# A change to a kernel

A Trainium2 kernel in raw Bass. Each change is traced through the code before it is run; then its result is given, and at the end why.

## The inputs

The reference program's inputs, by name, type and shape:

~~~text
x: float32 [100000, 64]
src: int32 [50000]
dst: int32 [50000]
edge_attr_32: float32 [50000, 32]
L0_gnn_u: float32 [16, 1]
L0_gnn_W1: float32 [97, 128]
L0_gnn_b1: float32 [128]
L0_gnn_W2: float32 [128, 64]
L0_gnn_b2: float32 [64]
L1_gnn_W: float32 [64, 64]
L1_gnn_b: float32 [64]
~~~

## The kernel

This version passes the check below. Parts that the changes do not touch are left out, as marked.

~~~python
from contextlib import ExitStack
import numpy as np
import concourse.bass as bass
from concourse import mybir
ALU = mybir.AluOpType
ACT = mybir.ActivationFunctionType
AX_X = mybir.AxisListType.X
F32 = mybir.dt.float32
I32 = mybir.dt.int32
P = 128
NODES, FEAT = 100000, 64
EDGES, EFEAT = 50000, 32
HID = 128
EPS = 1e-5
FLT_MAX = float(np.finfo(np.float32).max)
COLS = 512
LEVELS = 16
ROW_LEVELS = 9
EDGE_PARTS = 125
EDGE_COLS = EDGES // EDGE_PARTS
PAIR_COLS = EDGE_COLS // 2
HALF = NODES // 2
CODE0 = 30 * 256
SIGN_CODE = 65536
PAIR_BITS = 15
PAD = 2.0 ** 120
SKIP = 262144.0
TILES = COLS // P
GROUPS = 98
PER = 2
STEPS = GROUPS // PER
CHUNKS = GROUPS * TILES
STEP_CHUNKS = PER * TILES
PAIR_ROW = 2 * (EFEAT + 2)
HALF_ROW = EFEAT + 2
TROWS = 16
TILE = P * TROWS
N_PAD = STEPS * TILE
LAST = NODES - (STEPS - 1) * TILE
LAST_PARTS = LAST // TROWS
LN_ROWS = STEP_CHUNKS + TROWS
assert N_PAD >= NODES and LAST_PARTS * TROWS == LAST and GROUPS * COLS >= EDGES
C0_EARLY = 29
def gnn_kernel(nc, x, src, dst, edge_attr, u, W1, b1, W2, b2, W, b, out):
    edge_pairs = nc.dram_tensor("edge_pairs", (EDGES // 2, PAIR_ROW), F32, kind="Internal").ap()
    node_rows = nc.dram_tensor("node_rows", (N_PAD, 2, FEAT), F32, kind="Internal").ap()
    x1_table = nc.dram_tensor("x1_table", (N_PAD, FEAT), F32, kind="Internal").ap()
    g_table = nc.dram_tensor("g_table", (N_PAD, FEAT), F32, kind="Internal").ap()
    words = nc.dram_tensor("words", (P * COLS + 2,), F32, kind="Internal").ap()
    flags = nc.dram_tensor("flags", (3, P * COLS), F32, kind="Internal").ap()
    node_halves = node_rows.rearrange("n t f -> (n t) f")
    node_pairs = node_rows.rearrange("n t f -> n (t f)")
    with ExitStack() as ctx:
        def sb(name, shape, dt=F32):
            return ctx.enter_context(nc.sbuf_tensor(name, shape, dt))
        def ps(name, shape):
            return ctx.enter_context(nc.psum_tensor(name, shape, F32))
        def sem(name):
            return ctx.enter_context(nc.semaphore(name))
        src_i = sb("src_i", [P, EDGE_COLS], I32)
        dst_i = sb("dst_i", [P, EDGE_COLS], I32)
        src_f = sb("src_f", [P, EDGE_COLS])
        high = sb("high", [P, EDGE_COLS])
        code_i = sb("code_i", [P, EDGE_COLS], I32)
        code_s = sb("code_s", [P, EDGE_COLS], I32)
        pair_i = sb("pair_i", [P, EDGE_COLS], I32)
        pair_tile = sb("pair_tile", [P, PAIR_COLS, 2, HALF_ROW])
        K = [sb(f"K{n}", [P, COLS]) for n in range(2)]
        KT = [sb(f"KT{n}", [P, COLS]) for n in range(2)]
# ... lines 70 to 74 left out
        ident = sb("ident", [P, P])
        prev = sb("prev", [P, COLS])
        nxt = sb("nxt", [P, COLS])
        code_here = sb("code_here", [P, COLS], I32)
# ... lines 79 to 83 left out
        floor_f = sb("floor_f", [P, COLS])
        pair_f = sb("pair_f", [P, COLS])
        twin = sb("twin", [P, COLS])
        upper = sb("upper", [P, COLS])
        node = sb("node", [P, COLS])
        skip = sb("skip", [P, COLS])
        row_f = sb("row_f", [P, COLS])
        sentinel = sb("sentinel", [1, 1])
        one = sb("one", [P, 1])
        count = sb("count", [P, COLS])
        whole = sb("whole", [P, 1])
        row_ends = sb("row_ends", [1, 2 * P])
        row_counts = sb("row_counts", [1, P + 1])
        carry = sb("carry", [P, 1])
        inverse = sb("inverse", [P, COLS])
        pair_idx = sb("pair_idx", [P, GROUPS, TILES], I32)
        row_idx = sb("row_idx", [P, GROUPS, TILES], I32)
        g_idx = sb("g_idx", [P, GROUPS, TILES], I32)
# ... lines 102 to 115 left out
        eps = sb("eps", [P, 1])
# ... lines 117 to 143 left out
        gz = sb("gz", [P, STEP_CHUNKS, FEAT])
        gr = sb("gr", [P, STEP_CHUNKS, FEAT])
        gsum = sb("gsum", [P, STEP_CHUNKS])
        gmean = sb("gmean", [P, STEP_CHUNKS])
        spare = pair_tile[:].rearrange("p q t w -> p (q t w)")
        def carve(k):
            return spare[:, k * TROWS * FEAT:(k + 1) * TROWS * FEAT].rearrange("p (c f) -> p c f", f=FEAT)
        in_x1, in_g, z, zsq, z_out = ([carve(2 * k), carve(2 * k + 1)] for k in range(5))
        zvar = [sb(f"zvar{n}", [P, TROWS]) for n in range(2)]
        zstd = [sb(f"zstd{n}", [P, TROWS]) for n in range(2)]
        zrstd = [sb(f"zrstd{n}", [P, TROWS]) for n in range(2)]
        p_turn = [ps(f"p_turn{n}", [P, COLS]) for n in range(2)]
        p_feat = [ps(f"p_feat{n}", [FEAT, COLS]) for n in range(PER)]
        p_hid = [ps(f"p_hid{n}", [HID, COLS]) for n in range(PER)]
        p_rows_banks = ps("p_rows", [P, PER * COLS])
        p_rows = p_rows_banks[:].rearrange("p (n t f) -> p n t f", n=PER, f=FEAT)[:, :, 0:TILES, :]
        pool_stands, pe_stands, dve_stands = sem("pool_stands"), sem("pe_stands"), sem("dve_stands")
        src_in, dst_in, attr_in = sem("src_in"), sem("dst_in"), sem("attr_in")
        weights_in = sem("weights_in")
        ident_zero, ident_done = sem("ident_zero"), sem("ident_done")
        pair_iota, part_iota = sem("pair_iota"), sem("part_iota")
# ... lines 165 to 170 left out
        sorting = sem("sorting")
# ... lines 172 to 175 left out
        pairs_known = sem("pairs_known")
        counts_local, counts_turned, rows_counted, carry_turned, inverse_ready = (
            sem("counts_local"), sem("counts_turned"), sem("rows_counted"), sem("carry_turned"), sem("inverse_ready"))
        tables = sem("tables")
        c0_out = [sem(f"c0_out{n}") for n in range(2)]
        g0_out, x_out = sem("g0_out"), [sem(f"x_out{n}") for n in range(2)]
        in_idx = [sem(f"in_idx{n}") for n in range(PER)]
# ... lines 183 to 199 left out
        x1_ready, x1_out = sem("x1_ready"), sem("x1_out")
        x1_turned, aggr_ready, g_psum = sem("x1_turned"), sem("aggr_ready"), sem("g_psum")
        gz_ready, gr_ready, gsum_ready, gmean_ready, g_ready = sem("gz_ready"), sem("gr_ready"), sem("gsum_ready"), sem("gmean_ready"), sem("g_ready")
        z_in = [sem(f"z_in{n}") for n in range(2)]
        z_added, z_squared, zvar_ready, zstd_ready, zrstd_ready, z_done = sem("z_added"), sem("z_squared"), sem("zvar_ready"), sem("zstd_ready"), sem("zrstd_ready"), sem("z_done")
        out_done = [sem(f"out_done{n}") for n in range(2)]
        block = ctx.enter_context(nc.Block())
        def group_of(s, n):
            g = s * PER + n
            return bass.ds(g, 1) if not isinstance(g, int) else slice(g, g + 1)
        def tile_rows(t, parts=P):
            r = t * TILE
            return slice(r, r + parts * TROWS) if isinstance(t, int) else bass.ds(r, parts * TROWS)
        @block.sync
        def _(sp):
            sp.dma_start(src_i[0:EDGE_PARTS, :], src.rearrange("(p c) -> p c", p=EDGE_PARTS)).then_inc(src_in, 16)
            sp.dma_start(w1_u[:], W1[3 * EFEAT, :].rearrange("(h a) -> h a", a=1)).then_inc(weights_in, 16)
# ... lines 217 to 231 left out
            def first_delta(t, n):
                sp.dma_start(node_rows[tile_rows(t), 1, :].rearrange("(p c) f -> p c f", p=P),
                             c0_tile[:]).then_inc(c0_out[n], 16)
# ... lines 235 to 244 left out
            def load_flags(target, row, s, n, ready):
                at = (s * PER + n) * COLS
                cols = slice(at, at + COLS) if isinstance(at, int) else bass.ds(at, COLS)
                sp.dma_start(target, flags[row, cols].partition_broadcast(target.shape[0])).then_inc(ready[n], 16)
            def load_idx(slot, table, s, n, ready):
                sp.dma_start(slot[n][:], table[:, group_of(s, n), :].rearrange("p a t -> p (a t)")).then_inc(ready[n], 16)
# ... lines 251 to 292 left out
            def l1_load(s):
                if not (isinstance(s, int) and s == 0):
                    sp.wait_ge(l1_gathered, s * 16 * STEP_CHUNKS)
                for n in range(PER):
                    load_idx(idx_in, dst_idx, s, n, l1_in_idx)
                if not (isinstance(s, int) and s == 0):
                    sp.wait_ge(y_ready, s)
                sp.dma_start(near[:, STEP_CHUNKS:, :, :],
                             node_rows[tile_rows(s)].rearrange("(p c) t f -> p c t f", p=P)).then_inc(tile_in, 16)
            def l1_keep(s):
                sp.wait_ge(x1_ready, (s + 1) * 2)
                sp.dma_start(x1_table[tile_rows(s), :].rearrange("(p c) f -> p c f", p=P),
                             x1[:, STEP_CHUNKS:, :]).then_inc(x1_out, 16)
            def l1_flags(s):
                for n in range(PER):
                    if not (isinstance(s, int) and s == 0):
                        sp.wait_ge(aggr_ready, (s - 1) * PER + n + 1)
                    load_flags(same_b[n][:], 0, s, n, l1_flags_in)
            def l1_out(s):
                if not (isinstance(s, int) and s == 0):
                    sp.wait_ge(l1_scattered, s * 16 * STEP_CHUNKS)
                for n in range(PER):
                    load_idx(idx_out, g_idx, s, n, l1_out_idx)
            sp.wait_ge(averaged, GROUPS)
            l1_load(0)
            l1_flags(0)
            l1_out(0)
# ... lines 320 to 323 left out
            l1_keep(1)
            l1_flags(2)
            with sp.Fori(2, STEPS - 1) as s:
                l1_load(s + 1)
                l1_keep(s)
                l1_flags(s + 1)
                l1_out(s - 1)
            l1_keep(STEPS - 1)
            l1_out(STEPS - 2)
            l1_out(STEPS - 1)
            sp.wait_ge(l1_scattered, 16 * STEP_CHUNKS * STEPS)
            sp.wait_ge(x1_out, 16 * STEPS)
            def load_tile(t, n):
                sp.dma_start(in_x1[n], x1_table[tile_rows(t), :].rearrange("(p c) f -> p c f", p=P)).then_inc(z_in[n], 16)
                sp.dma_start(in_g[n], g_table[tile_rows(t), :].rearrange("(p c) f -> p c f", p=P)).then_inc(z_in[n], 16)
            load_tile(0, 0)
            load_tile(1, 1)
            with sp.Fori(1, STEPS // 2) as i:
                for n in range(2):
                    sp.wait_ge(z_added, (i - 1) * 2 + n + 1)
                    load_tile(i * 2 + n, n)
            sp.wait_ge(z_added, STEPS - 2)
            load_tile(STEPS - 1, 0)
        @block.gpsimd
        def _(pool):
            pool.iota(pair_i[:], pattern=[[1, PAIR_COLS], [0, 2]], base=0,
# ... lines 350 to 355 left out
            def gather(n, target, table, top, ready):
                pool.sem_inc(pool_stands, 1)
                for t in range(TILES):
                    pool.indirect_dma_start(out=target(t), out_offset=None, in_=table,
                                            in_offset=bass.IndirectOffsetOnAxis(ap=idx_in[n][:, t:t + 1], axis=0),
                                            bounds_check=top, oob_is_err=False).then_inc(ready, 16)
            def scatter(n, source, table, top, ready):
                pool.sem_inc(pool_stands, 1)
                for t in range(TILES):
                    pool.indirect_dma_start(out=table, in_=source(t), in_offset=None,
                                            out_offset=bass.IndirectOffsetOnAxis(ap=idx_out[n][:, t:t + 1], axis=0),
                                            bounds_check=top, oob_is_err=False).then_inc(ready, 16)
            def l0_gather(s, first=False):
                for n in range(PER):
                    pool.wait_ge(in_idx[n], (s + 1) * 16)
                    if not first:
                        pool.wait_ge(attrs_turned, (s - 1) * PER + n + 1)
                        pool.wait_ge(dst_kept, (s - 1) * PER + n + 1)
                    gather(n, lambda t, n=n: pairs[n][:, t, :], edge_pairs, EDGES // 2 - 1, gathered[n])
            def l0_scatter(s):
                for n in range(PER):
                    pool.wait_ge(out_idx[n], (s + 1) * 16)
                    pool.wait_ge(delta_ready, s * PER + n + 1)
                    scatter(n, lambda t, n=n: delta[n][:, t, :], node_halves, 2 * N_PAD - 1, scattered[n])
# ... lines 380 to 392 left out
            def l1_gather(s, first=False):
                if not first:
                    pool.wait_ge(y_ready, s)
                for n in range(PER):
                    pool.wait_ge(l1_in_idx[n], (s + 1) * 16)
                    gather(n, lambda t, n=n: near[:, n * TILES + t, :, :].rearrange("p t f -> p (t f)"),
                           node_pairs, N_PAD - 1, l1_gathered)
            def l1_scatter(s):
                pool.wait_ge(g_ready, s + 1)
                for n in range(PER):
                    pool.wait_ge(l1_out_idx[n], (s + 1) * 16)
                    scatter(n, lambda t, n=n: delta[n][:, t, :], g_table, N_PAD - 1, l1_scattered)
# ... lines 405 to 413 left out
        def _(act):
# ... lines 415 to 435 left out
            def keep_table(n, to):
                act.wait_ge(idx_turned, n + 1)
                turned_v = p_turn[n % 2][:].rearrange("p (t g) -> p g t", t=TILES)
                act.activation(to[:], turned_v[:, 0:GROUPS, :], ACT.Copy).then_inc(idx_kept, 1)
# ... lines 440 to 447 left out
            def l0_hidden(s, first=False):
                for n in range(PER):
                    act.wait_ge(hid_psum, s * PER + n + 1)
                    if not first:
                        act.wait_ge(delta_psum, (s - 1) * PER + n + 1)
                    act.activation(hidden[n][:], p_hid[n][:], ACT.Relu, bias=c1[:, 0:1]).then_inc(hid_ready, 1)
                act.dma_start(g_table[tile_rows(s), :].rearrange("(p c) f -> p c f", p=P), g0_tile[:]).then_inc(g0_out, 16)
# ... lines 455 to 459 left out
            def l1_square(s):
                act.wait_ge(yc_ready, s + 1)
                act.activation(ysq[:], yc[:], ACT.Square).then_inc(ysq_ready, 1)
            def l1_deviation(s):
                act.wait_ge(yvar_ready, s + 1)
                act.activation(ystd[:], yvar[:], ACT.Sqrt, bias=eps[:, 0:1], scale=1.0 / FEAT).then_inc(ystd_ready, 1)
            l1_square(0)
            l1_deviation(0)
            with act.Fori(1, STEPS) as s:
                l1_square(s)
                act.wait_ge(gz_ready, s)
                act.activation(gr[:], gz[:], ACT.Relu).then_inc(gr_ready, 1)
                l1_deviation(s)
            act.wait_ge(gz_ready, STEPS)
            act.activation(gr[:], gz[:], ACT.Relu).then_inc(gr_ready, 1)
            def square(t, n):
                act.wait_ge(z_added, t + 1)
                act.activation(zsq[n], z[n], ACT.Square).then_inc(z_squared, 1)
            def deviation(t, n):
                act.wait_ge(zvar_ready, t + 1)
                act.activation(zstd[n][:], zvar[n][:], ACT.Sqrt, bias=eps[:, 0:1], scale=1.0 / FEAT).then_inc(zstd_ready, 1)
            def store(t, n, parts=P):
                act.wait_ge(z_done, t + 1)
                act.dma_start(out[tile_rows(t, parts), :].rearrange("(p c) f -> p c f", p=parts),
                              z_out[n][0:parts]).then_inc(out_done[n], 16)
            square(0, 0)
            square(1, 1)
            deviation(0, 0)
            with act.Fori(1, STEPS // 2) as i:
                for n in range(2):
                    square(i * 2 + n, n)
                    deviation(i * 2 + n - 1, 1 - n)
                    store(i * 2 + n - 2, n)
            t = STEPS - 1
            square(t, 0)
            deviation(t - 1, 1)
            store(t - 2, 0)
            deviation(t, 0)
            store(t - 1, 1)
            store(t, 0, LAST_PARTS)
            act.wait_ge(out_done[0], 16 * (STEPS // 2 + 1))
            act.wait_ge(out_done[1], 16 * (STEPS // 2))
        @block.tensor
        def _(pe):
            pe.wait_ge(c1_relu_ready, 1)
# ... lines 505 to 526 left out
                ins.then_inc(idx_turned, 1)
            pe.wait_ge(counts_local, 1)
            pe.transpose(p_hid[1][0:1, 0:P], count[:, COLS - 1:COLS], ident[:])
            pe.transpose(p_hid[1][0:1, P:2 * P], whole[:], ident[:]).then_inc(counts_turned, 1)
            pe.wait_ge(rows_counted, 1)
            pe.transpose(p_hid[1][:, 2 * P:2 * P + 1], row_counts[0:1, 0:P], ident[0:1, 0:1]).then_inc(carry_turned, 1)
            def l0_turn(s, n, first=False):
                pe.wait_ge(edge_picked, s * PER + n + 1)
                if not first:
                    pe.wait_ge(maxed, (s - 1) * PER + n + 1)
                for t in range(TILES):
                    ins = pe.transpose(p_feat[n][0:EFEAT, t * P:(t + 1) * P], pairs[n][:, t, 0:EFEAT], ident[:])
                ins.then_inc(attrs_turned, 1)
            def l0_mlp_in(s, n, first=False):
                pe.wait_ge(averaged, s * PER + n + 1)
                if not first:
                    pe.wait_ge(hid_ready, (s - 1) * PER + n + 1)
                pe.matmul(p_hid[n][:], w1[:], feats[n][:], start=True, stop=True).then_inc(hid_psum, 1)
# ... lines 545 to 552 left out
            def l0_pe(s, first=False):
                l0_turn(s, 0, first)
                l0_mlp_in(s, 0, first)
                l0_turn(s, 1, first)
                l0_mlp_out(s, 0, first)
                l0_mlp_in(s, 1, first)
                l0_mlp_out(s, 1, first)
# ... lines 560 to 587 left out
        def _(dve):
            steps = [0]
            def link(ins):
                steps[0] += 1
                ins.then_inc(sorting, 1)
                dve.wait_ge(sorting, steps[0])
            def mark(ins):
                steps[0] += 1
                ins.then_inc(sorting, 1)
# ... lines 597 to 603 left out
            q = slice(0, EDGE_PARTS)
            dve.wait_ge(src_in, 16)
            link(dve.tensor_copy(src_f[q, :], src_i[q, :]))
            link(dve.tensor_scalar(high[q, :], src_f[q, :], float(HALF), float(SIGN_CODE - HALF), ALU.is_ge, ALU.mult))
            link(dve.scalar_tensor_tensor(out=code_i[q, :], in0=src_f[q, :], scalar=float(CODE0), in1=high[q, :],
                                          op0=ALU.add, op1=ALU.add))
            link(dve.tensor_scalar(code_s[q, :], code_i[q, :], PAIR_BITS, None, ALU.logical_shift_left))
            dve.wait_ge(pair_iota, 1)
# ... lines 612 to 664 left out
            link(dve.tensor_scalar(code_here[:], here[:].bitcast(I32), PAIR_BITS, None, ALU.logical_shift_right))
            link(dve.tensor_scalar(pair_bits[:], here[:].bitcast(I32), 2 ** PAIR_BITS - 1, None, ALU.bitwise_and))
            dve.tensor_copy(pair_f[:], pair_bits[:]).then_inc(pairs_known, 1)
            link(dve.tensor_scalar(upper[:], code_here[:], float(SIGN_CODE), float(HALF - SIGN_CODE), ALU.is_ge, ALU.mult))
            link(dve.scalar_tensor_tensor(out=node[:], in0=code_here[:], scalar=float(-CODE0), in1=upper[:],
                                          op0=ALU.add, op1=ALU.add))
            dve.wait_ge(near_words, 32)
            mark(dve.tensor_scalar(code_prev[:], prev[:].bitcast(I32), PAIR_BITS, None, ALU.logical_shift_right))
            link(dve.tensor_scalar(code_next[:], nxt[:].bitcast(I32), PAIR_BITS, None, ALU.logical_shift_right))
# ... lines 674 to 678 left out
            link(dve.tensor_scalar(skip[:], ends[:], SKIP, 1.0, ALU.mult, ALU.add))
            dve.scalar_tensor_tensor(out=row_f[:], in0=node[:], scalar=2.0, in1=skip[:],
                                     op0=ALU.mult, op1=ALU.add).then_inc(tables, 1)
            ones = one[:, 0:1].broadcast_to([P, COLS])
            mark(dve.tensor_tensor_scan(count[:], same[:], ones, 0.0, ALU.mult, ALU.add))
            dve.tensor_reduce(whole[:], same[:], AX_X, ALU.min).then_inc(counts_local, 1)
            dve.wait_ge(counts_turned, 1)
            link(dve.tensor_copy(row_ends[:], p_hid[1][0:1, 0:2 * P]))
            dve.tensor_tensor_scan(row_counts[:, 1:P + 1], row_ends[:, P:2 * P], row_ends[:, 0:P], 0.0,
                                   ALU.mult, ALU.add).then_inc(rows_counted, 1)
            dve.wait_ge(carry_turned, 1)
            link(dve.tensor_copy(carry[:], p_hid[1][:, 2 * P:2 * P + 1]))
            link(dve.tensor_tensor_scan(count[:], same[:], ones, carry[:, 0:1], ALU.mult, ALU.add))
            dve.reciprocal(inverse[:], count[:]).then_inc(inverse_ready, 1)
            def l0_pick(s, n):
                g = s * PER + n
                at = group_of(s, n)
                dve.wait_ge(gathered[n], (s + 1) * 16 * TILES)
                dve.tensor_tensor(wrong[n][:], pairs[n][:, :, EFEAT + 1], node_at[:, at, :].rearrange("p a t -> p (a t)"),
                                  ALU.not_equal).then_inc(edge_known, 1)
                dve.wait_ge(edge_known, g + 1)
                dve.tensor_tensor(odd[n][:], wrong[n][:], twin_at[:, at, :].rearrange("p a t -> p (a t)"),
                                  ALU.max).then_inc(edge_odd, 1)
                dve.wait_ge(edge_odd, g + 1)
                dve.sem_inc(dve_stands, 1)
                dve.copy_predicated(out=pairs[n][:, :, 0:HALF_ROW], mask=odd[n][:].unsqueeze(2).broadcast_to([P, TILES, HALF_ROW]),
                                    data=pairs[n][:, :, HALF_ROW:PAIR_ROW]).then_inc(edge_picked, 1)
                dve.wait_ge(edge_picked, g + 1)
                dve.tensor_copy(dst_idx[:, at, :].rearrange("p a t -> p (a t)"), pairs[n][:, :, EFEAT]).then_inc(dst_kept, 1)
# ... lines 708 to 722 left out
            def l0_delta(s, n, first=False):
                dve.wait_ge(delta_psum, s * PER + n + 1)
                if not first:
                    dve.wait_ge(scattered[n], s * 16 * TILES)
                dve.tensor_tensor(delta[n][:], p_rows[:, n, :, :],
                                  b2_b[:].unsqueeze(1).broadcast_to([P, TILES, FEAT]), ALU.add).then_inc(delta_ready, 1)
            def l0_dve(s, first=False):
                for n in range(PER):
                    l0_pick(s, n)
                    l0_scan(s, n, first)
                for n in range(PER):
                    l0_delta(s, n, first)
# ... lines 735 to 739 left out
            inv = 1.0 / FEAT
            def rows_b(a, rows=LN_ROWS):
                return a[:].unsqueeze(2).broadcast_to([P, rows, FEAT])
            def l1_norm(s, first=False):
                dve.wait_ge(l1_gathered, (s + 1) * 16 * STEP_CHUNKS)
                dve.wait_ge(tile_in, (s + 1) * 16)
                dve.tensor_tensor(y[:], near[:, :, 0, :], near[:, :, 1, :], ALU.add).then_inc(y_ready, 1)
                dve.wait_ge(y_ready, s + 1)
                dve.tensor_reduce(ysum[:], y[:], AX_X, ALU.add).then_inc(ysum_ready, 1)
                dve.wait_ge(ysum_ready, s + 1)
                dve.tensor_scalar(ymean[:], ysum[:], inv, None, ALU.mult).then_inc(ymean_ready, 1)
                dve.wait_ge(ymean_ready, s + 1)
                dve.tensor_tensor(yc[:], y[:], rows_b(ymean), ALU.subtract).then_inc(yc_ready, 1)
            def l1_scale(s, first=False):
                dve.wait_ge(ysq_ready, s + 1)
                dve.tensor_reduce(yvar[:], ysq[:], AX_X, ALU.add).then_inc(yvar_ready, 1)
                dve.wait_ge(ystd_ready, s + 1)
                dve.reciprocal(yrstd[:], ystd[:]).then_inc(yrstd_ready, 1)
                dve.wait_ge(yrstd_ready, s + 1)
                if not first:
                    dve.wait_ge(x1_turned, s * PER)
                    dve.wait_ge(x1_out, s * 16)
                for rows in (slice(0, STEP_CHUNKS), slice(STEP_CHUNKS, LN_ROWS)):
                    n_rows = rows.stop - rows.start
                    dve.tensor_tensor(x1[:, rows, :], yc[:, rows, :],
                                      yrstd[:, rows].unsqueeze(2).broadcast_to([P, n_rows, FEAT]), ALU.mult).then_inc(x1_ready, 1)
            def l1_sum(s, first=False):
                for n in range(PER):
                    g = s * PER + n
                    dve.wait_ge(x1_turned, g + 1)
                    dve.wait_ge(l1_flags_in[n], (s + 1) * 16)
                    if not first:
                        dve.wait_ge(g_psum, (s - 1) * PER + n + 1)
                    if not (first and n == 0):
                        dve.wait_ge(aggr_ready, g)
                    dve.tensor_tensor_scan(aggr[n][:], same_b[n][:], p_feat[n][:], aggr[1 - n][:, COLS - 1:COLS],
                                           ALU.mult, ALU.add).then_inc(aggr_ready, 1)
            def l1_bias(s):
                dve.wait_ge(g_psum, (s + 1) * PER)
                dve.tensor_tensor(gz[:].rearrange("p (n t) f -> p n t f", n=PER), p_rows,
                                  b_b[:].unsqueeze(1).unsqueeze(1).broadcast_to([P, PER, TILES, FEAT]),
                                  ALU.add).then_inc(gz_ready, 1)
            def l1_centre(s, first=False):
                dve.wait_ge(gr_ready, s + 1)
                dve.tensor_reduce(gsum[:], gr[:], AX_X, ALU.add).then_inc(gsum_ready, 1)
                dve.wait_ge(gsum_ready, s + 1)
                dve.tensor_scalar(gmean[:], gsum[:], inv, None, ALU.mult).then_inc(gmean_ready, 1)
                dve.wait_ge(gmean_ready, s + 1)
                if not first:
                    dve.wait_ge(l1_scattered, s * 16 * STEP_CHUNKS)
                for n in range(PER):
                    ins = dve.tensor_tensor(delta[n][:], gr[:, n * TILES:(n + 1) * TILES, :],
                                            gmean[:, n * TILES:(n + 1) * TILES].unsqueeze(2).broadcast_to([P, TILES, FEAT]),
                                            ALU.subtract)
                ins.then_inc(g_ready, 1)
            for n in range(PER):
                dve.wait_ge(scattered[n], 16 * TILES * STEPS)
            l1_norm(0)
            l1_scale(0, first=True)
            l1_sum(0, first=True)
            l1_norm(1)
            l1_bias(0)
            l1_scale(1)
            l1_sum(1)
            l1_centre(0, first=True)
            with dve.Fori(2, STEPS) as s:
                l1_norm(s)
                l1_bias(s - 1)
                l1_scale(s)
                l1_sum(s)
                l1_centre(s - 1)
            l1_bias(STEPS - 1)
            l1_centre(STEPS - 1)
            def add(t, n, first=False):
                dve.wait_ge(z_in[n], (t // 2 + 1) * 32 if isinstance(t, int) else (t + (2 - n)) * 16)
                dve.tensor_tensor(z[n], in_x1[n], in_g[n], ALU.add).then_inc(z_added, 1)
            def variance(t, n):
                dve.wait_ge(z_squared, t + 1)
                dve.tensor_reduce(zvar[n][:], zsq[n], AX_X, ALU.add).then_inc(zvar_ready, 1)
                dve.wait_ge(zstd_ready, t + 1)
                dve.reciprocal(zrstd[n][:], zstd[n][:]).then_inc(zrstd_ready, 1)
                dve.wait_ge(zrstd_ready, t + 1)
            def scale(t, n, first=False):
                if not first:
                    dve.wait_ge(out_done[n], (t // 2) * 16 if isinstance(t, int) else (t - n) * 8)
                dve.tensor_tensor(z_out[n], z[n], rows_b(zrstd[n], TROWS), ALU.mult).then_inc(z_done, 1)
            add(0, 0)
            add(1, 1)
            variance(0, 0)
            scale(0, 0, first=True)
            dve.wait_ge(z_done, 1)
            add(2, 0)
            variance(1, 1)
            scale(1, 1, first=True)
            dve.wait_ge(z_done, 2)
            add(3, 1)
            variance(2, 0)
            scale(2, 0)
            with dve.Fori(2, STEPS // 2) as i:
                for n in range(2):
                    dve.wait_ge(z_done, i * 2 + n - 1)
                    dve.wait_ge(z_in[n], (i + 1) * 32)
                    dve.tensor_tensor(z[n], in_x1[n], in_g[n], ALU.add).then_inc(z_added, 1)
                    variance(i * 2 + n - 1, 1 - n)
                    dve.wait_ge(out_done[1 - n], (i - 1 + n) * 16)
                    dve.tensor_tensor(z_out[1 - n], z[1 - n], rows_b(zrstd[1 - n], TROWS), ALU.mult).then_inc(z_done, 1)
            dve.wait_ge(z_done, STEPS - 2)
            add(STEPS - 1, 0)
            variance(STEPS - 2, 1)
            scale(STEPS - 2, 1)
            variance(STEPS - 1, 0)
            scale(STEPS - 1, 0)
_INS = ["x", "src", "dst", "edge_attr_32", "L0_gnn_u", "L0_gnn_W1", "L0_gnn_b1", "L0_gnn_W2", "L0_gnn_b2", "L1_gnn_W", "L1_gnn_b"]
def kernel(**inputs):
    import numpy as _np
    import concourse.bacc as _bacc
    from concourse import mybir as _mybir
    from concourse.bass_utils import run_bass_kernel_spmd as _run
    nc = _bacc.Bacc("TRN2", target_bir_lowering=False, num_devices=1)
    arrays, args = {}, []
    for name in _INS:
        a = _np.ascontiguousarray(inputs[name])
        arrays[f"in_{name}"] = a
        args.append(nc.dram_tensor(f"in_{name}", a.shape, _mybir.dt.from_np(a.dtype), kind="ExternalInput").ap())
    args.append(nc.dram_tensor("out_0", (NODES, FEAT), F32, kind="ExternalOutput").ap())
    gnn_kernel(nc, *args)
    r = _run(nc, [arrays], core_ids=[0])
    return r.results[0]["out_0"]
~~~

## The check

Each version is built for the chip and then run in the instruction-level simulator with its race detector on. The run must end, and the outputs must be finite and agree with the reference within bounds. A version can fail by a data race, a semaphore race, a deadlock, NaN or inf, wrong values, a read of memory that it has not written, or a refusal by the build. The simulator fills memory that was never written with NaN and refuses most reads of bytes that still belong to an earlier tile. The race detector takes semaphore waits and drains, with what follows from them, as order. Queue order serves between TensorE's matmuls and transposes, except in the row-tile case below; on another engine it does not order a compute instruction's write after an earlier compute instruction's read, whatever the distance. It also counts as data races, when nothing orders them, two engines on one PSUM bank and 32-partition quadrant, reads included; two matmuls from different row tiles of one tiling mode into one bank and quadrant; and two Pool instructions in which different Q7 cores both read or both write the same 16 partitions, the cores being counted from each operand's start partition. A wait on an engine's compute instruction covers its earlier compute instructions. Most reads of SBUF or PSUM bytes last written under another tensor's name are refused, padding included.

## Change 1, to the kernel above

~~~diff
--- before.py
+++ after.py
@@ -40,6 +40,10 @@
 LAST_PARTS = LAST // TROWS
 LN_ROWS = STEP_CHUNKS + TROWS
 assert N_PAD >= NODES and LAST_PARTS * TROWS == LAST and GROUPS * COLS >= EDGES
+NO_TILE = 64
+SETTLE = 2
+TILE_BITS = TILE.bit_length() - 1
+assert TILE == 1 << TILE_BITS
 C0_EARLY = 29
 def gnn_kernel(nc, x, src, dst, edge_attr, u, W1, b1, W2, b2, W, b, out):
     edge_pairs = nc.dram_tensor("edge_pairs", (EDGES // 2, PAIR_ROW), F32, kind="Internal").ap()
@@ -60,7 +64,8 @@
         src_i = sb("src_i", [P, EDGE_COLS], I32)
         dst_i = sb("dst_i", [P, EDGE_COLS], I32)
         src_f = sb("src_f", [P, EDGE_COLS])
-        high = sb("high", [P, EDGE_COLS])
+        low = sb("low", [P, EDGE_COLS])
+        far = sb("far", [P, EDGE_COLS])
         code_i = sb("code_i", [P, EDGE_COLS], I32)
         code_s = sb("code_s", [P, EDGE_COLS], I32)
         pair_i = sb("pair_i", [P, EDGE_COLS], I32)
@@ -84,7 +89,9 @@
         floor_f = sb("floor_f", [P, COLS])
         pair_f = sb("pair_f", [P, COLS])
         twin = sb("twin", [P, COLS])
-        upper = sb("upper", [P, COLS])
+        lower = sb("lower", [P, COLS])
+        off = sb("off", [P, COLS])
+        back2 = sb("back2", [P, COLS])
         node = sb("node", [P, COLS])
         skip = sb("skip", [P, COLS])
         row_f = sb("row_f", [P, COLS])
@@ -95,6 +102,12 @@
         row_ends = sb("row_ends", [1, 2 * P])
         row_counts = sb("row_counts", [1, P + 1])
         carry = sb("carry", [P, 1])
+        row_node = sb("row_node", [1, P], I32)
+        row_tile = sb("row_tile", [1, P], I32)
+        settled = sb("settled", [1, STEPS])
+        normed = sb("normed", [1, STEPS + 1])
+        idle = sb("idle", [1, STEPS])
+        plan = sb("plan", [1, STEPS + 1], I32)
         inverse = sb("inverse", [P, COLS])
         pair_idx = sb("pair_idx", [P, GROUPS, TILES], I32)
         row_idx = sb("row_idx", [P, GROUPS, TILES], I32)
@@ -148,16 +161,17 @@
         spare = pair_tile[:].rearrange("p q t w -> p (q t w)")
         def carve(k):
             return spare[:, k * TROWS * FEAT:(k + 1) * TROWS * FEAT].rearrange("p (c f) -> p c f", f=FEAT)
-        in_x1, in_g, z, zsq, z_out = ([carve(2 * k), carve(2 * k + 1)] for k in range(5))
-        zvar = [sb(f"zvar{n}", [P, TROWS]) for n in range(2)]
-        zstd = [sb(f"zstd{n}", [P, TROWS]) for n in range(2)]
-        zrstd = [sb(f"zrstd{n}", [P, TROWS]) for n in range(2)]
+        in_x1, in_g, z, zsq, z_out = (carve(k) for k in range(5))
+        zvar = sb("zvar", [P, TROWS])
+        zstd = sb("zstd", [P, TROWS])
+        zrstd = sb("zrstd", [P, TROWS])
         p_turn = [ps(f"p_turn{n}", [P, COLS]) for n in range(2)]
         p_feat = [ps(f"p_feat{n}", [FEAT, COLS]) for n in range(PER)]
         p_hid = [ps(f"p_hid{n}", [HID, COLS]) for n in range(PER)]
         p_rows_banks = ps("p_rows", [P, PER * COLS])
         p_rows = p_rows_banks[:].rearrange("p (n t f) -> p n t f", n=PER, f=FEAT)[:, :, 0:TILES, :]
         pool_stands, pe_stands, dve_stands = sem("pool_stands"), sem("pe_stands"), sem("dve_stands")
+        sp_stands, act_stands = sem("sp_stands"), sem("act_stands")
         src_in, dst_in, attr_in = sem("src_in"), sem("dst_in"), sem("attr_in")
         weights_in = sem("weights_in")
         ident_zero, ident_done = sem("ident_zero"), sem("ident_done")
@@ -176,6 +190,7 @@
         pairs_known = sem("pairs_known")
         counts_local, counts_turned, rows_counted, carry_turned, inverse_ready = (
             sem("counts_local"), sem("counts_turned"), sem("rows_counted"), sem("carry_turned"), sem("inverse_ready"))
+        plan_ready = sem("plan_ready")
         tables = sem("tables")
         c0_out = [sem(f"c0_out{n}") for n in range(2)]
         g0_out, x_out = sem("g0_out"), [sem(f"x_out{n}") for n in range(2)]
@@ -200,9 +215,10 @@
         x1_ready, x1_out = sem("x1_ready"), sem("x1_out")
         x1_turned, aggr_ready, g_psum = sem("x1_turned"), sem("aggr_ready"), sem("g_psum")
         gz_ready, gr_ready, gsum_ready, gmean_ready, g_ready = sem("gz_ready"), sem("gr_ready"), sem("gsum_ready"), sem("gmean_ready"), sem("g_ready")
-        z_in = [sem(f"z_in{n}") for n in range(2)]
-        z_added, z_squared, zvar_ready, zstd_ready, zrstd_ready, z_done = sem("z_added"), sem("z_squared"), sem("zvar_ready"), sem("zstd_ready"), sem("zrstd_ready"), sem("z_done")
-        out_done = [sem(f"out_done{n}") for n in range(2)]
+        z_in, z_free = sem("z_in"), sem("z_free")
+        z_added, z_squared, zvar_ready, zstd_ready, zrstd_ready, z_done = (
+            sem("z_added"), sem("z_squared"), sem("zvar_ready"), sem("zstd_ready"), sem("zrstd_ready"), sem("z_done"))
+        out_done = sem("out_done")
         block = ctx.enter_context(nc.Block())
         def group_of(s, n):
             g = s * PER + n
@@ -210,6 +226,9 @@
         def tile_rows(t, parts=P):
             r = t * TILE
             return slice(r, r + parts * TROWS) if isinstance(t, int) else bass.ds(r, parts * TROWS)
+        def planned(tile):
+            return nc.s_assert_within(tile, 0, STEPS - 2, skip_runtime_bounds_check_because=
+                                      "plan holds NO_TILE or more where the branch is not taken, else a tile before the last")
         @block.sync
         def _(sp):
             sp.dma_start(src_i[0:EDGE_PARTS, :], src.rearrange("(p c) -> p c", p=EDGE_PARTS)).then_inc(src_in, 16)
@@ -313,6 +332,12 @@
                     sp.wait_ge(l1_scattered, s * 16 * STEP_CHUNKS)
                 for n in range(PER):
                     load_idx(idx_out, g_idx, s, n, l1_out_idx)
+            def norm_load(t):
+                sp.wait_ge(z_added, t + 1)
+                sp.wait_ge(x1_out, (t + 1) * 16)
+                sp.dma_start(in_x1, x1_table[tile_rows(t), :].rearrange("(p c) f -> p c f", p=P)).then_inc(z_in, 16)
+                sp.dma_start(in_g, g_table[tile_rows(t), :].rearrange("(p c) f -> p c f", p=P)).then_inc(z_in, 16)
+            sp.wait_ge(plan_ready, 1)
             sp.wait_ge(averaged, GROUPS)
             l1_load(0)
             l1_flags(0)
@@ -324,26 +349,29 @@
             l1_keep(1)
             l1_flags(2)
             with sp.Fori(2, STEPS - 1) as s:
+                tile = sp.value_load(plan[0:1, bass.ds(s, 1)], min_val=0, max_val=NO_TILE + STEPS)
                 l1_load(s + 1)
+                with sp.If(tile < NO_TILE):
+                    norm_load(planned(tile))
+                with sp.Else():
+                    sp.sem_inc(sp_stands, 1)
                 l1_keep(s)
                 l1_flags(s + 1)
                 l1_out(s - 1)
+            tile = sp.value_load(plan[0:1, STEPS - 1:STEPS], min_val=0, max_val=NO_TILE + STEPS)
+            with sp.If(tile < NO_TILE):
+                norm_load(planned(tile))
+            with sp.Else():
+                sp.sem_inc(sp_stands, 1)
             l1_keep(STEPS - 1)
             l1_out(STEPS - 2)
             l1_out(STEPS - 1)
             sp.wait_ge(l1_scattered, 16 * STEP_CHUNKS * STEPS)
             sp.wait_ge(x1_out, 16 * STEPS)
-            def load_tile(t, n):
-                sp.dma_start(in_x1[n], x1_table[tile_rows(t), :].rearrange("(p c) f -> p c f", p=P)).then_inc(z_in[n], 16)
-                sp.dma_start(in_g[n], g_table[tile_rows(t), :].rearrange("(p c) f -> p c f", p=P)).then_inc(z_in[n], 16)
-            load_tile(0, 0)
-            load_tile(1, 1)
-            with sp.Fori(1, STEPS // 2) as i:
-                for n in range(2):
-                    sp.wait_ge(z_added, (i - 1) * 2 + n + 1)
-                    load_tile(i * 2 + n, n)
-            sp.wait_ge(z_added, STEPS - 2)
-            load_tile(STEPS - 1, 0)
+            done = sp.value_load(plan[0:1, STEPS:STEPS + 1], min_val=0, max_val=STEPS - 2)
+            with sp.Fori(done, STEPS - 1) as t:
+                norm_load(t)
+            norm_load(STEPS - 1)
         @block.gpsimd
         def _(pool):
             pool.iota(pair_i[:], pattern=[[1, PAIR_COLS], [0, 2]], base=0,
@@ -463,42 +491,49 @@
             def l1_deviation(s):
                 act.wait_ge(yvar_ready, s + 1)
                 act.activation(ystd[:], yvar[:], ACT.Sqrt, bias=eps[:, 0:1], scale=1.0 / FEAT).then_inc(ystd_ready, 1)
+            def norm_square(t):
+                act.wait_ge(z_added, t + 2)
+                act.activation(zsq, z, ACT.Square).then_inc(z_squared, 1)
+            def norm_deviation(t):
+                act.wait_ge(zvar_ready, t + 1)
+                act.activation(zstd[:], zvar[:], ACT.Sqrt, bias=eps[:, 0:1], scale=1.0 / FEAT).then_inc(zstd_ready, 1)
+            def norm_store(t, parts=P):
+                act.wait_ge(z_done, t + 1)
+                act.dma_start(out[tile_rows(t, parts), :].rearrange("(p c) f -> p c f", p=parts),
+                              z_out[0:parts]).then_inc(out_done, 16)
+                act.wait_ge(out_done, (t + 1) * 16)
+                act.sem_inc(z_free, 1)
             l1_square(0)
             l1_deviation(0)
-            with act.Fori(1, STEPS) as s:
+            l1_square(1)
+            act.wait_ge(gz_ready, 1)
+            act.activation(gr[:], gz[:], ACT.Relu).then_inc(gr_ready, 1)
+            l1_deviation(1)
+            act.wait_ge(plan_ready, 1)
+            act.sem_inc(z_free, 1)
+            with act.Fori(2, STEPS) as s:
+                tile = act.value_load(plan[0:1, bass.ds(s, 1)], min_val=0, max_val=NO_TILE + STEPS)
                 l1_square(s)
                 act.wait_ge(gz_ready, s)
                 act.activation(gr[:], gz[:], ACT.Relu).then_inc(gr_ready, 1)
                 l1_deviation(s)
+                with act.If(tile < NO_TILE):
+                    tile = planned(tile)
+                    norm_square(tile)
+                    norm_deviation(tile)
+                    norm_store(tile)
+                with act.Else():
+                    act.sem_inc(act_stands, 1)
             act.wait_ge(gz_ready, STEPS)
             act.activation(gr[:], gz[:], ACT.Relu).then_inc(gr_ready, 1)
-            def square(t, n):
-                act.wait_ge(z_added, t + 1)
-                act.activation(zsq[n], z[n], ACT.Square).then_inc(z_squared, 1)
-            def deviation(t, n):
-                act.wait_ge(zvar_ready, t + 1)
-                act.activation(zstd[n][:], zvar[n][:], ACT.Sqrt, bias=eps[:, 0:1], scale=1.0 / FEAT).then_inc(zstd_ready, 1)
-            def store(t, n, parts=P):
-                act.wait_ge(z_done, t + 1)
-                act.dma_start(out[tile_rows(t, parts), :].rearrange("(p c) f -> p c f", p=parts),
-                              z_out[n][0:parts]).then_inc(out_done[n], 16)
-            square(0, 0)
-            square(1, 1)
-            deviation(0, 0)
-            with act.Fori(1, STEPS // 2) as i:
-                for n in range(2):
-                    square(i * 2 + n, n)
-                    deviation(i * 2 + n - 1, 1 - n)
-                    store(i * 2 + n - 2, n)
-            t = STEPS - 1
-            square(t, 0)
-            deviation(t - 1, 1)
-            store(t - 2, 0)
-            deviation(t, 0)
-            store(t - 1, 1)
-            store(t, 0, LAST_PARTS)
-            act.wait_ge(out_done[0], 16 * (STEPS // 2 + 1))
-            act.wait_ge(out_done[1], 16 * (STEPS // 2))
+            done = act.value_load(plan[0:1, STEPS:STEPS + 1], min_val=0, max_val=STEPS - 2)
+            with act.Fori(done, STEPS - 1) as t:
+                norm_square(t)
+                norm_deviation(t)
+                norm_store(t)
+            norm_square(STEPS - 1)
+            norm_deviation(STEPS - 1)
+            norm_store(STEPS - 1, LAST_PARTS)
         @block.tensor
         def _(pe):
             pe.wait_ge(c1_relu_ready, 1)
@@ -527,9 +562,10 @@
                 ins.then_inc(idx_turned, 1)
             pe.wait_ge(counts_local, 1)
             pe.transpose(p_hid[1][0:1, 0:P], count[:, COLS - 1:COLS], ident[:])
-            pe.transpose(p_hid[1][0:1, P:2 * P], whole[:], ident[:]).then_inc(counts_turned, 1)
+            pe.transpose(p_hid[1][0:1, P:2 * P], whole[:], ident[:])
+            pe.transpose(p_hid[1][0:1, 2 * P:3 * P], node[:, 0:1], ident[:]).then_inc(counts_turned, 1)
             pe.wait_ge(rows_counted, 1)
-            pe.transpose(p_hid[1][:, 2 * P:2 * P + 1], row_counts[0:1, 0:P], ident[0:1, 0:1]).then_inc(carry_turned, 1)
+            pe.transpose(p_hid[1][:, 3 * P:3 * P + 1], row_counts[0:1, 0:P], ident[0:1, 0:1]).then_inc(carry_turned, 1)
             def l0_turn(s, n, first=False):
                 pe.wait_ge(edge_picked, s * PER + n + 1)
                 if not first:
@@ -604,8 +640,11 @@
             q = slice(0, EDGE_PARTS)
             dve.wait_ge(src_in, 16)
             link(dve.tensor_copy(src_f[q, :], src_i[q, :]))
-            link(dve.tensor_scalar(high[q, :], src_f[q, :], float(HALF), float(SIGN_CODE - HALF), ALU.is_ge, ALU.mult))
-            link(dve.scalar_tensor_tensor(out=code_i[q, :], in0=src_f[q, :], scalar=float(CODE0), in1=high[q, :],
+            mark(dve.tensor_scalar(low[q, :], src_f[q, :], float(HALF), float(SIGN_CODE), ALU.is_lt, ALU.mult))
+            link(dve.tensor_scalar(far[q, :], src_f[q, :], HALF - 0.5, None, ALU.subtract))
+            link(dve.scalar_tensor_tensor(out=far[q, :], in0=far[q, :], scalar=-1.0, in1=far[q, :],
+                                          op0=ALU.mult, op1=ALU.max))
+            link(dve.scalar_tensor_tensor(out=code_i[q, :], in0=far[q, :], scalar=CODE0 - 0.5, in1=low[q, :],
                                           op0=ALU.add, op1=ALU.add))
             link(dve.tensor_scalar(code_s[q, :], code_i[q, :], PAIR_BITS, None, ALU.logical_shift_left))
             dve.wait_ge(pair_iota, 1)
@@ -665,9 +704,13 @@
             link(dve.tensor_scalar(code_here[:], here[:].bitcast(I32), PAIR_BITS, None, ALU.logical_shift_right))
             link(dve.tensor_scalar(pair_bits[:], here[:].bitcast(I32), 2 ** PAIR_BITS - 1, None, ALU.bitwise_and))
             dve.tensor_copy(pair_f[:], pair_bits[:]).then_inc(pairs_known, 1)
-            link(dve.tensor_scalar(upper[:], code_here[:], float(SIGN_CODE), float(HALF - SIGN_CODE), ALU.is_ge, ALU.mult))
-            link(dve.scalar_tensor_tensor(out=node[:], in0=code_here[:], scalar=float(-CODE0), in1=upper[:],
-                                          op0=ALU.add, op1=ALU.add))
+            link(dve.tensor_scalar(lower[:], code_here[:], float(SIGN_CODE), None, ALU.is_ge))
+            link(dve.scalar_tensor_tensor(out=off[:], in0=lower[:], scalar=float(-SIGN_CODE), in1=code_here[:],
+                                          op0=ALU.mult, op1=ALU.add))
+            link(dve.tensor_scalar(back2[:], off[:], 2.0, 1.0 - 2 * CODE0, ALU.mult, ALU.add))
+            link(dve.tensor_tensor(back2[:], back2[:], lower[:], ALU.mult))
+            link(dve.scalar_tensor_tensor(out=node[:], in0=off[:], scalar=float(HALF - CODE0), in1=back2[:],
+                                          op0=ALU.add, op1=ALU.subtract))
             dve.wait_ge(near_words, 32)
             mark(dve.tensor_scalar(code_prev[:], prev[:].bitcast(I32), PAIR_BITS, None, ALU.logical_shift_right))
             link(dve.tensor_scalar(code_next[:], nxt[:].bitcast(I32), PAIR_BITS, None, ALU.logical_shift_right))
@@ -679,6 +722,8 @@
             link(dve.tensor_scalar(skip[:], ends[:], SKIP, 1.0, ALU.mult, ALU.add))
             dve.scalar_tensor_tensor(out=row_f[:], in0=node[:], scalar=2.0, in1=skip[:],
                                      op0=ALU.mult, op1=ALU.add).then_inc(tables, 1)
+            mark(dve.memset(settled[:], 0.0))
+            mark(dve.memset(normed[:, 0:1], 0.0))
             ones = one[:, 0:1].broadcast_to([P, COLS])
             mark(dve.tensor_tensor_scan(count[:], same[:], ones, 0.0, ALU.mult, ALU.add))
             dve.tensor_reduce(whole[:], same[:], AX_X, ALU.min).then_inc(counts_local, 1)
@@ -686,8 +731,18 @@
             link(dve.tensor_copy(row_ends[:], p_hid[1][0:1, 0:2 * P]))
             dve.tensor_tensor_scan(row_counts[:, 1:P + 1], row_ends[:, P:2 * P], row_ends[:, 0:P], 0.0,
                                    ALU.mult, ALU.add).then_inc(rows_counted, 1)
+            link(dve.tensor_copy(row_node[:], p_hid[1][0:1, 2 * P:3 * P]))
+            link(dve.tensor_scalar(row_tile[:], row_node[:], TILE_BITS, None, ALU.logical_shift_right))
+            first_rows = slice(PER, PER * (STEPS - SETTLE), PER)
+            link(dve.tensor_copy(settled[:, SETTLE + 1:STEPS], row_tile[:, first_rows]))
+            link(dve.tensor_tensor_scan(normed[:, 1:STEPS + 1], one[0:1, 0:1].broadcast_to([1, STEPS]), settled[:],
+                                        0.0, ALU.add, ALU.min))
+            link(dve.tensor_tensor(idle[:], normed[:, 0:STEPS], normed[:, 1:STEPS + 1], ALU.is_equal))
+            mark(dve.scalar_tensor_tensor(out=plan[:, 0:STEPS], in0=idle[:], scalar=float(NO_TILE), in1=normed[:, 0:STEPS],
+                                          op0=ALU.mult, op1=ALU.add))
+            dve.tensor_copy(plan[:, STEPS:STEPS + 1], normed[:, STEPS:STEPS + 1]).then_inc(plan_ready, 1)
             dve.wait_ge(carry_turned, 1)
-            link(dve.tensor_copy(carry[:], p_hid[1][:, 2 * P:2 * P + 1]))
+            link(dve.tensor_copy(carry[:], p_hid[1][:, 3 * P:3 * P + 1]))
             link(dve.tensor_tensor_scan(count[:], same[:], ones, carry[:, 0:1], ALU.mult, ALU.add))
             dve.reciprocal(inverse[:], count[:]).then_inc(inverse_ready, 1)
             def l0_pick(s, n):
@@ -740,16 +795,20 @@
             inv = 1.0 / FEAT
             def rows_b(a, rows=LN_ROWS):
                 return a[:].unsqueeze(2).broadcast_to([P, rows, FEAT])
-            def l1_norm(s, first=False):
+            def l1_norm(s):
                 dve.wait_ge(l1_gathered, (s + 1) * 16 * STEP_CHUNKS)
                 dve.wait_ge(tile_in, (s + 1) * 16)
                 dve.tensor_tensor(y[:], near[:, :, 0, :], near[:, :, 1, :], ALU.add).then_inc(y_ready, 1)
+                tile = None
+                if not isinstance(s, int):
+                    tile = dve.value_load(plan[0:1, bass.ds(s, 1)], min_val=0, max_val=NO_TILE + STEPS)
                 dve.wait_ge(y_ready, s + 1)
                 dve.tensor_reduce(ysum[:], y[:], AX_X, ALU.add).then_inc(ysum_ready, 1)
                 dve.wait_ge(ysum_ready, s + 1)
                 dve.tensor_scalar(ymean[:], ysum[:], inv, None, ALU.mult).then_inc(ymean_ready, 1)
                 dve.wait_ge(ymean_ready, s + 1)
                 dve.tensor_tensor(yc[:], y[:], rows_b(ymean), ALU.subtract).then_inc(yc_ready, 1)
+                return tile
             def l1_scale(s, first=False):
                 dve.wait_ge(ysq_ready, s + 1)
                 dve.tensor_reduce(yvar[:], ysq[:], AX_X, ALU.add).then_inc(yvar_ready, 1)
@@ -794,6 +853,18 @@
                 ins.then_inc(g_ready, 1)
             for n in range(PER):
                 dve.wait_ge(scattered[n], 16 * TILES * STEPS)
+            def norm_add(t):
+                dve.wait_ge(z_in, (t + 1) * 32)
+                dve.tensor_tensor(z, in_x1, in_g, ALU.add).then_inc(z_added, 1)
+            def norm_scale(t):
+                dve.wait_ge(z_squared, t + 1)
+                dve.tensor_reduce(zvar[:], zsq, AX_X, ALU.add).then_inc(zvar_ready, 1)
+                dve.wait_ge(zstd_ready, t + 1)
+                dve.reciprocal(zrstd[:], zstd[:]).then_inc(zrstd_ready, 1)
+                dve.wait_ge(zrstd_ready, t + 1)
+                dve.wait_ge(z_free, t + 1)
+                dve.tensor_tensor(z_out, z, rows_b(zrstd, TROWS), ALU.mult).then_inc(z_done, 1)
+            dve.sem_inc(z_added, 1)
             l1_norm(0)
             l1_scale(0, first=True)
             l1_sum(0, first=True)
@@ -803,52 +874,27 @@
             l1_sum(1)
             l1_centre(0, first=True)
             with dve.Fori(2, STEPS) as s:
-                l1_norm(s)
+                tile = l1_norm(s)
                 l1_bias(s - 1)
+                with dve.If(tile < NO_TILE):
+                    norm_add(planned(tile))
+                with dve.Else():
+                    dve.sem_inc(dve_stands, 1)
                 l1_scale(s)
                 l1_sum(s)
+                with dve.If(tile < NO_TILE):
+                    norm_scale(planned(tile))
+                with dve.Else():
+                    dve.sem_inc(dve_stands, 1)
                 l1_centre(s - 1)
             l1_bias(STEPS - 1)
             l1_centre(STEPS - 1)
-            def add(t, n, first=False):
-                dve.wait_ge(z_in[n], (t // 2 + 1) * 32 if isinstance(t, int) else (t + (2 - n)) * 16)
-                dve.tensor_tensor(z[n], in_x1[n], in_g[n], ALU.add).then_inc(z_added, 1)
-            def variance(t, n):
-                dve.wait_ge(z_squared, t + 1)
-                dve.tensor_reduce(zvar[n][:], zsq[n], AX_X, ALU.add).then_inc(zvar_ready, 1)
-                dve.wait_ge(zstd_ready, t + 1)
-                dve.reciprocal(zrstd[n][:], zstd[n][:]).then_inc(zrstd_ready, 1)
-                dve.wait_ge(zrstd_ready, t + 1)
-            def scale(t, n, first=False):
-                if not first:
-                    dve.wait_ge(out_done[n], (t // 2) * 16 if isinstance(t, int) else (t - n) * 8)
-                dve.tensor_tensor(z_out[n], z[n], rows_b(zrstd[n], TROWS), ALU.mult).then_inc(z_done, 1)
-            add(0, 0)
-            add(1, 1)
-            variance(0, 0)
-            scale(0, 0, first=True)
-            dve.wait_ge(z_done, 1)
-            add(2, 0)
-            variance(1, 1)
-            scale(1, 1, first=True)
-            dve.wait_ge(z_done, 2)
-            add(3, 1)
-            variance(2, 0)
-            scale(2, 0)
-            with dve.Fori(2, STEPS // 2) as i:
-                for n in range(2):
-                    dve.wait_ge(z_done, i * 2 + n - 1)
-                    dve.wait_ge(z_in[n], (i + 1) * 32)
-                    dve.tensor_tensor(z[n], in_x1[n], in_g[n], ALU.add).then_inc(z_added, 1)
-                    variance(i * 2 + n - 1, 1 - n)
-                    dve.wait_ge(out_done[1 - n], (i - 1 + n) * 16)
-                    dve.tensor_tensor(z_out[1 - n], z[1 - n], rows_b(zrstd[1 - n], TROWS), ALU.mult).then_inc(z_done, 1)
-            dve.wait_ge(z_done, STEPS - 2)
-            add(STEPS - 1, 0)
-            variance(STEPS - 2, 1)
-            scale(STEPS - 2, 1)
-            variance(STEPS - 1, 0)
-            scale(STEPS - 1, 0)
+            done = dve.value_load(plan[0:1, STEPS:STEPS + 1], min_val=0, max_val=STEPS - 2)
+            with dve.Fori(done, STEPS - 1) as t:
+                norm_add(t)
+                norm_scale(t)
+            norm_add(STEPS - 1)
+            norm_scale(STEPS - 1)
 _INS = ["x", "src", "dst", "edge_attr_32", "L0_gnn_u", "L0_gnn_W1", "L0_gnn_b1", "L0_gnn_W2", "L0_gnn_b2", "L1_gnn_W", "L1_gnn_b"]
 def kernel(**inputs):
     import numpy as _np
~~~

### Trace

**Step 1. Inventory, in diff order.**
- Constants: `NO_TILE` 64, `SETTLE` 2, `TILE_BITS` 11.
- SBUF: `high`/`upper` give way to `low`, `far`, `lower`, `off`, `back2`. New one-partition rows are `row_node`, `row_tile`, `settled`, `normed`, `idle`, `plan`.
- The carved final-norm tiles and `zvar`, `zstd`, `zrstd` become single-buffered.
- Semaphores: `sp_stands`, `act_stands`, `plan_ready` and `z_free` are added; `z_in` and `out_done` become single.
- SP: `norm_load` runs under `If` inside the layer-1 loop, then in a tail loop.
- Act: `norm_square`, `norm_deviation` and `norm_store` are placed the same way.
- PE: a third transpose goes into `p_hid[1]` columns 256:384; the carry transpose moves to column 384.
- DVE: new node encoding and decoding, a plan computation after `rows_counted`, `norm_add`/`norm_scale`, and a tail loop.

**Step 2. Does the new code round-trip?** For src 0, `far` is 49999.5 and the code is 49999.5 + 7679.5 + 65536 = 123215. It decodes to `lower` 1, `off` 57679, `back2` = 115358 + 1 - 15360 = 99999, and `node` = 57679 + 42320 - 99999 = 0. For src 49999, `off` is 7680 and `back2` is 1, giving 50000 - 1 = 49999. For src 50000, `off` is 7680 and `back2` is 0, giving 50000. All values are exact in fp32. The lower half carries the sign bit with magnitude falling as src rises, so an ascending sort gives ascending nodes. Padding 2^120 has code 247*256 = 63232 and node 105552; its row, 211105 even before `SKIP` is added, is beyond `2 * N_PAD - 1` = 200703. The numbers agree. The in-place `far` operation is elementwise and each step is linked.

**Step 3. Plan values.** `first_rows` is slice(2, 94, 2), 46 entries, and `settled[:, 3:49]` is 46 entries. Thus `settled[s]` is the tile of the first node in step s-2. The scan gives `normed[j+1] = min(normed[j] + 1, settled[j])`, with `normed[0..3]` equal to 0. At s=2, `idle` is 1 and `plan` is 64, so the branch is not taken. At s=3, tile 0 can run. The last possible value of `normed[49]` is 46, within `STEPS - 2` = 47. The bounds hold.

**Step 4. PSUM around the new transposes.** The third transpose reads `node[:, 0:1]`. PE waits `counts_local`, incremented by a DVE instruction later than the linked `node` write, so that read is ordered. `p_hid[1]` is [128, 512] fp32, exactly one 2 KiB bank. Who reads it afterwards?

DVE waits `counts_turned`, copies `row_ends` from `p_hid[1][0:1, 0:2 * P]` through `link`, then issues the scan with `.then_inc(rows_counted, 1)`. The next DVE line is the new `link(dve.tensor_copy(row_node[:], p_hid[1][0:1, 2 * P:3 * P]))`.

PE meanwhile does `pe.wait_ge(rows_counted, 1)` and then `pe.transpose(p_hid[1][:, 3 * P:3 * P + 1], ...)`, writing partitions 0-127 of that bank. Is the copy before that transpose? The increment sits on the scan, which precedes the copy in DVE order. The wait covers the scan and older instructions, not the copy behind it. Is the transpose before the copy? DVE waits `carry_turned` only after the whole plan computation. Neither direction has an order.

Columns 256:384 and column 384 are disjoint bytes, but both accesses touch quadrant 0 of one bank. The Trainium skill's PSUM page makes the collision unit bank by 32-partition quadrant, not address, with TensorE write against VectorE read included. Before the change DVE's read of `row_ends` completed before `rows_counted`, so the old carry transpose met no reader. The conflict stands.

**Step 5. Plan readers.** SP and Act wait `plan_ready`. DVE's own `value_load` comes after the linked `carry` copy, whose wait on `sorting` covers the plan writes. That closes all three.

**Step 6. Does an early load read settled rows?** At SP iteration s, `l1_out(s - 2)` ran in the previous trip and waited `l1_scattered` at (s-2)*128, thus steps 0..s-3. For s=3 this is step 0, and tile 0 needs exactly the groups before row 2. For s=48 it is steps 0..45. Tiles below step s-2's first-node tile end in those steps. The x1 side waits `x1_out` at (t+1)*16, and keeps are one at a time because `l1_scale` waits `x1_out`. Closed.

**Step 7. Can the branches deadlock?** DVE in iteration s writes `y` before `norm_add`. SP's `l1_load(s + 1)` needs `y_ready` s+1, which that write gives, and then loads the tile. Act's `norm_square` needs `z_added` t+2: one standing increment plus adds 0..t. `z_free` starts at 1, then rises once per completed store, so `norm_scale(0)` passes at 1 and `norm_scale(1)` after store 0. Act has already issued `gr` before its branch, so `l1_centre(s - 1)` is served. No cycle appears in the printed parts; the middle of `l1_pe` is left out.

**Step 8. Reuse of the single `z`.** `norm_add(t + 1)` overwrites `z`, which the last instruction of `norm_scale(t)` reads. In the main loop, `l1_centre(s - 1)` lies between them, and its wait on `gsum_ready` covers the scale. In the tail `norm_scale(t)` is followed directly by `norm_add(t + 1)`, which waits only `z_in` at (t+2)*32. SP issues that load after `z_added` reaches t+2, meaning add t, not scale t. Nothing waits `z_done` on DVE.

Since `done` is at most 47, t=47 always runs in the tail and `norm_add(48)` follows it. Queue order on VectorE does not count for a write after a read. The removed block had `dve.wait_ge(z_done, ...)` at each such place. This is a second unordered pair, later in the run.

**Step 9. Other single buffers.** `z_out` is guarded by `z_free`, incremented after `out_done` is waited. `zsq` is rewritten only after `z_added` t+2. In the main loop that follows `zvar`'s reduce. In the tail, `norm_scale(t)` waits `zrstd_ready`, which covers the reduce, before `norm_add(t + 1)`. `in_x1` and `in_g` are guarded by `z_added` t+1. These close.

**Step 10. Space.** The additions are roughly 8 KB per partition, with small savings. The total cannot be formed because allocations are left out.

**Step 11. Forecast.** The first fault met is the unordered pair on the `p_hid[1]` bank: DVE's `row_node` copy against PE's carry transpose, both released after the same scan. No wait orders them on any schedule. The unordered `z` overwrite in the tail ranks second and is the same kind. The arithmetic and the plan look sound, so a data race is the expected failure.

Verdict before the run: it fails with a data race (chance of passing: 4 in 100).

### Result

The version failed with a data race.

~~~text
PsumBankConflict: PSUM bank conflict (core 0): PE WRITE(p_hid1) and the earlier DVE READ(p_hid1) both use PSUM bank 5, partitions 0-31, and nothing orders them: the earlier instruction is DVE instruction #337 and engine PE is only synchronized with DVE instructions through #336.
Prior Instruction I-1928 : DVE TensorCopy out=[dt.int32@row_node_set:[[128, 1], [1, 128]]] in=[dt.float32@p_hid1_set+256:[[512, 1], [1, 128]]]  update:S[sorting]++1
Current Instruction I-1263 :  PE Matmult wait:S[rows_counted]>=1 out=[dt.float32@p_hid1_set+384:[[512, 128], [1, 1]]] in=[dt.float32@ident_set:[[128, 1], [1, 1]], dt.float32@row_counts_set:[[129, 1], [1, 128]]] start_tensor_calc=True stop_tensor_calc=True is_transpose=True tile_size=(32, 128) tile_position=(0, 0)  update:S[carry_turned]++1
~~~

## Trying a fix

Steps 4 and 11 found this. DVE #337 is the `row_node` copy; #336 is the scan that raises `rows_counted`, releasing PE's write at column 384 of bank 5. The copy must precede that increment. Step 8's unordered tail overwrite of `z` needs a `z_done` wait.

~~~diff
--- before.py
+++ after.py
@@ -730,7 +730,7 @@
             dve.wait_ge(counts_turned, 1)
             link(dve.tensor_copy(row_ends[:], p_hid[1][0:1, 0:2 * P]))
+            link(dve.tensor_copy(row_node[:], p_hid[1][0:1, 2 * P:3 * P]))
             dve.tensor_tensor_scan(row_counts[:, 1:P + 1], row_ends[:, P:2 * P], row_ends[:, 0:P], 0.0,
                                    ALU.mult, ALU.add).then_inc(rows_counted, 1)
-            link(dve.tensor_copy(row_node[:], p_hid[1][0:1, 2 * P:3 * P]))
             link(dve.tensor_scalar(row_tile[:], row_node[:], TILE_BITS, None, ALU.logical_shift_right))
             first_rows = slice(PER, PER * (STEPS - SETTLE), PER)
@@ -865,4 +865,5 @@
                 dve.wait_ge(z_free, t + 1)
                 dve.tensor_tensor(z_out, z, rows_b(zrstd, TROWS), ALU.mult).then_inc(z_done, 1)
+                dve.wait_ge(z_done, t + 1)
             dve.sem_inc(z_added, 1)
             l1_norm(0)
~~~

Both DVE reads of the bank now finish before `rows_counted` rises, so PE's carry transpose meets no reader. The wait on `z_done` at t + 1 orders each read of `z` and `zrstd` before the next write; it depends only on the instruction in front of it, so it adds no deadlock. Semaphore and SBUF totals are unchanged. The remaining risk is the early reads of `g_table` beside indirect scatters, and ordering that rests on left-out lines. Chance of passing: 77 in 100.

The patched version passed the check.

The run confirms that the patched kernel passes the check; it was not run on a chip. The patch cures the bank conflict and keeps the whole change. The added `z_done` wait is needed in the tail, but no run tested that hunk alone. Inside the layer-1 loop it is more order than needed, since `l1_centre` already separates the two accesses. No further place in the printed lines shows the slip.

## Why change 1 failed

The rule that decides the case is in the message and on the PSUM page of the Trainium skill: two engines on one bank and 32-partition quadrant need an order even at different addresses. Before the change no DVE read of that bank stood between the scan that raises `rows_counted` and the wait for `carry_turned`; the change put the `row_node` copy there.

For `z` the rule is the check's own: queue order on VectorE does not order a write after an earlier read, so a wait that covers the read, or a drain, has to stand between them.

A chip can be harmed by the bank conflict: the skill gives `PSUM_COLLISION`, status 1004 and wrong reader data when the accesses overlap. Whether they overlap here was not run on a chip.

The trace in hindsight. Step 4 decided it, naming the exact pair, the bank and the reason that the wait falls short. One remark in step 7 cannot be checked: it says that the middle of `l1_pe` is left out, but no line of a function by that name is printed. The recounts hold: code 123215 and node 0, 46 entries in `first_rows`, `normed[49]` at most 46. The SBUF additions come to 7512 bytes per partition once the replaced `high` and `upper` are subtracted, before the 192 bytes saved on `zvar`, `zstd` and `zrstd`. That fits "roughly 8 KB" only as a net figure; the new tensors alone take 11160 bytes.

Of the two faults, the failing run settles the one in step 4 only. The second fault, in step 8, follows from the printed lines but was not reached by that run. The patched version lacks it, because `norm_scale` now ends with a wait for `z_done` at t + 1. Its pass shows that the space left open in step 10 suffices, and that no deadlock of the kind asked about in step 7 arose in the checked run.

To carry over. When a PSUM read is added after an instruction whose increment releases another engine, check, if the released engine touches the same bank and quadrant, even in other columns, that the read completes before that increment, or waits until the released access has finished, or is covered by a further wait of the released engine ahead of its access. When a double buffer becomes single, look for a wait that covers its last read, or a drain, ahead of the next write.
